# A change to a kernel

A Trainium2 kernel in raw Bass. Each change is traced through the code before it is run; then its result is given, and at the end why.

## The inputs

The reference program's inputs, by name, type and shape:

~~~text
x: float32 [16, 128, 256]
ctx_2048: float32 [16, 128, 256]
mask_BxS2_bk0: bool [16, 128]
L0_attn_ln_g: float32 [256]
L0_attn_ln_b: float32 [256]
L0_attn_Wq: float32 [256, 256]
L0_attn_bq: float32 [256]
L0_attn_Wk: float32 [256, 256]
L0_attn_bk: float32 [256]
L0_attn_Wv: float32 [256, 256]
L0_attn_bv: float32 [256]
L0_attn_Wo: float32 [256, 256]
L0_attn_bo: float32 [256]
L0_xattn_norm_w: float32 [256]
L0_xattn_wq: float32 [256, 256]
L0_xattn_wk: float32 [256, 256]
L0_xattn_wv: float32 [256, 256]
L0_xattn_wo: float32 [256, 256]
L0_xattn_wg: float32 [256, 256]
L0_ffn_gate_w: float32 [8, 256]
L0_ffn_wd: float32 [8, 64, 256]
L0_ffn_bd: float32 [8, 64]
L0_ffn_wu: float32 [8, 256, 64]
L0_ffn_bu: float32 [8, 256]
L0_ffn_ws_d: float32 [64, 256]
L0_ffn_bs_d: float32 [64]
L0_ffn_ws_u: float32 [256, 64]
L0_ffn_bs_u: float32 [256]
~~~

## The kernel

This version passes the check below. Parts that the changes do not touch are left out, as marked.

~~~python
import concourse.bass as bass
from concourse import mybir
from contextlib import ExitStack
F32 = mybir.dt.float32
BF16 = mybir.dt.bfloat16
U8 = mybir.dt.uint8
ALU = mybir.AluOpType
ACT = mybir.ActivationFunctionType
AX = mybir.AxisListType
NB = 16
P = 128
D = 256
KC = D // P
NH = 16
DH = D // NH
NR = 4
NE = 8
BD = 64
EC = NE * BD // P
SCALE = DH ** -0.5
BIG = -1.0e30
EPS_LN = 1e-5
EPS_RMS = 1e-6
def decoder_layer(nc, x, ctx_in, mask, cols_in, rows_in, wa_in, wo_a_in, wb_in, wdn_in, wup_in, wsu_in,
                  bsd_in, out):
    es = ExitStack()
    with es:
        def sb(name, shape, dt=F32):
            return es.enter_context(nc.sbuf_tensor(name, shape, dt))
        def sem(name):
            return es.enter_context(nc.semaphore(name))
        identf = sb("identf", [P, P])
        identb = sb("identb", [P, P], BF16)
        ones = sb("ones", [P, P])
        onesb = sb("onesb", [P, P], BF16)
        neg_half, eps_ln, eps_rms = (sb(n, [P, 1]) for n in ("neg_half", "eps_ln", "eps_rms"))
        causal = sb("causal", [P, P], BF16)
        head_row = sb("head_row", [P, NH, P], BF16)
        parity = sb("parity", [P, 2])
        expert_row = sb("expert_row", [P, EC, P], BF16)
        wa = sb("wa", [P, KC, 3, D])
        wo_a = sb("wo_a", [P, KC, D])
        wb = sb("wb", [P, KC, 5, D])
        wdn = sb("wdn", [P, KC, NE * BD + BD + NE])
        wup = sb("wup", [P, EC, D])
        wsu = sb("wsu", [P, D])
# ... lines 47 to 52 left out
        rows = sb("rows", [1, 2, D])
        bvb = sb("bvb", [P, KC, P])
# ... lines 55 to 57 left out
        valid = sb("valid", [P, NB])
# ... lines 59 to 66 left out
        q_a, q_b = (sb(n, [P, KC, 2, P]) for n in ("q_a", "q_b"))
        k_a, k_b = (sb(n, [P, KC, P]) for n in ("k_a", "k_b"))
# ... lines 69 to 75 left out
        nmt_a, nmt_b = (sb(n, [P, P], BF16) for n in ("nmt_a", "nmt_b"))
# ... lines 77 to 79 left out
        y_a, y_b, y_c = (sb(n, [P, D]) for n in ("y_a", "y_b", "y_c"))
# ... lines 81 to 85 left out
        x2_b = sb("x2_b", [P, D])
        o_out = [sb(f"o_out{i}", [P, D]) for i in range(2)]
        st_x, st_a, st_b, st_c = (sb(n, [P, 6]) for n in ("st_x", "st_a", "st_b", "st_c"))
        mv_x, mv_a, mv_b, mv_c = (sb(n, [P, 2]) for n in ("mv_x", "mv_a", "mv_b", "mv_c"))
        ve_x, ve_a, ve_b, ve_c = (sb(n, [P, 1]) for n in ("ve_x", "ve_a", "ve_b", "ve_c"))
        rs_x, rs_a, rs_b, rs_c = (sb(n, [P, 1]) for n in ("rs_x", "rs_a", "rs_b", "rs_c"))
# ... lines 92 to 100 left out
        comb3_t = sb("comb3_t", [P, P], BF16)
        h = sb("h", [P, EC, P])
        hs = sb("hs", [P, P])
        hc = sb("hc", [P, EC, P])
        S = es.enter_context(nc.psum_tensor("S", [P, NR, 2, 2, P], F32))
        G = [es.enter_context(nc.psum_tensor(f"G{i}", [P, 512], F32)) for i in range(4)]
        m_in, vec_in, wa_ld, wo_ld, wb_ld, wc_ld = (sem(n) for n in "m_in vec_in wa_ld wo_ld wb_ld wc_ld".split())
        x_ld = [sem(f"x_ld{i}") for i in range(2)]
        c_ld = [sem(f"c_ld{i}") for i in range(2)]
        out_st = [sem(f"out_st{i}") for i in range(2)]
        k_pool, k_fill, k_dve, k_pe, k_ready = (sem(n) for n in "k_pool k_fill k_dve k_pe k_ready".split())
        (xn_mv, xn_ve, xn_rs, xn_ok, xbo_ok, t1_mm, t1_sb, qa_mm, ka_mm, qa_sb, ka_sb, v_mm, v_sb, sma_mm, nma_ok,
         mta_mm, mta_sb, sta_mm, ea_ok, em_ok, sa_mm, oa_mm, oa_sb, woa_mm, ya_ok, mva_ok, vea_ok, rsa_ok,
         rm1, rm2, rm3, rma_ok, xr_ok) = (sem(n) for n in (
             "xn_mv xn_ve xn_rs xn_ok xbo_ok t1_mm t1_sb qa_mm ka_mm qa_sb ka_sb v_mm v_sb sma_mm nma_ok "
             "mta_mm mta_sb sta_mm ea_ok em_ok sa_mm oa_mm oa_sb woa_mm ya_ok mva_ok vea_ok rsa_ok "
             "rm1 rm2 rm3 rma_ok xr_ok").split())
# ... lines 118 to 126 left out
        def wait(eng, signal, n):
            if isinstance(n, int):
                n = min(n, NB)
                if n <= 0:
                    return
            eng.wait_ge(signal, n)
        def schedule(eng, step):
            for s in (0, 1):
                step(s, s % 2)
            with eng.Fori(2, NB - 3, 2) as i:
                step(i, 0)
                step(i + 1, 1)
            for s in range(NB - 2, NB + 2):
                step(s, s % 2)
        def live(s, lag):
            return not isinstance(s, int) or 0 <= s - lag < NB
        block = es.enter_context(nc.Block())
        @block.sync
        def _(sp):
            def load_x(b, p):
                sp.dma_start(x_in[p][:, :], x[bass.ds(b, 1), :, :].rearrange("a t d -> (a t) d")).then_inc(x_ld[p], 16)
            def load_c(b, p):
                sp.dma_start(c_in[p][:, :], ctx_in[bass.ds(b, 1), :, :].rearrange("a t d -> (a t) d")).then_inc(c_ld[p], 16)
            load_x(0, 0)
            sp.dma_start(vecs[:, :], cols_in).then_inc(vec_in, 16)
            sp.dma_start(wa[:, :, :, :], wa_in).then_inc(wa_ld, 16)
            load_c(0, 0)
            load_x(1, 1)
            sp.dma_start(wb[:, :, :, :], wb_in).then_inc(wb_ld, 16)
            def step(s, p):
                if not isinstance(s, int) or s + 2 < NB:
                    wait(sp, xn_ok, s + 1)
                    wait(sp, xbo_ok, s + 1)
                    load_x(s + 2, p)
                if not isinstance(s, int) or s + 1 < NB:
                    sp.wait_ge(t1_mm, s + 1)
                    load_c(s + 1, 1 - p)
                if live(s, 2):
                    wait(sp, out_ok, s - 1)
                    sp.dma_start(out[bass.ds(s - 2, 1), :, :].rearrange("a t d -> (a t) d"),
                                 o_out[p][:, :]).then_inc(out_st[p], 16)
            schedule(sp, step)
            for p in range(2):
                sp.wait_ge(out_st[p], 16 * NB // 2)
        @block.gpsimd
        def _(pool):
            gp = nc.gpsimd
            gp.memset(identf[:, :], 0.0)
            gp.memset(identb[:, :], 0.0).then_inc(k_pool, 1)
            pool.wait_ge(k_pool, 1)
            gp.affine_select(out=identf[:, :], in_=identf[:, :], compare_op=ALU.not_equal, fill=1.0,
                             base=0, pattern=[[-1, P]], channel_multiplier=1)
            gp.affine_select(out=identb[:, :], in_=identb[:, :], compare_op=ALU.not_equal, fill=1.0,
                             base=0, pattern=[[-1, P]], channel_multiplier=1).then_inc(k_pool, 1)
            def patterns():
                gp.memset(causal[:, :], 0.0)
                gp.memset(head_row[:, :, :], 1.0)
                gp.memset(expert_row[:, :, :], 0.0).then_inc(k_pool, 1)
                pool.wait_ge(k_pool, 3)
                gp.affine_select(out=causal[:, :], in_=causal[:, :], compare_op=ALU.is_ge, fill=BIG,
                                 base=0, pattern=[[-1, P]], channel_multiplier=1)
                gp.affine_select(out=head_row[:, :, :], in_=head_row[:, :, :], compare_op=ALU.is_equal, fill=0.0,
                                 base=0, pattern=[[1, NH], [0, P]], channel_multiplier=-1)
                for part in range(3):
                    if part:
                        pool.wait_ge(k_pool, 3 + part)
                    last = gp.affine_select(out=expert_row[:, :, :].rearrange("e j (a b) -> e j a b", a=2),
                                            in_=expert_row[:, :, :].rearrange("e j (a b) -> e j a b", a=2),
                                            compare_op=ALU.not_equal, fill=0.5, base=NE * part,
                                            pattern=[[2, EC], [1, 2], [0, BD]], channel_multiplier=-1)
                    last.then_inc(k_pool, 1)
            def rstd(ve, mv, rs, mv_ok, ve_ok, rs_ok, n, eps):
                wait(pool, mv_ok, n)
                gp.tensor_tensor(ve[:, :], mv[:, 1:2], eps, ALU.add).then_inc(ve_ok, 1)
                wait(pool, ve_ok, n)
                gp.tensor_tensor(rs[:, :], ve[:, :], neg_half[:, :], ALU.pow).then_inc(rs_ok, 1)
            def first(n, p):
                rstd(ve_x, mv_x, rs_x, xn_mv, xn_ve, xn_rs, n, eps_ln[:, :])
                if isinstance(n, int) and n == 1:
                    patterns()
                    pool.wait_ge(k_ready, 1)
                wait(pool, ya_ok, n - 2)
                gp.tensor_tensor(x_bo[p][:, :], x_in[p][:, :], row_bc[:, 0, :], ALU.add).then_inc(xbo_ok, 1)
            pool.wait_ge(k_fill, 1)
            first(1, 0)
            def step(s, p):
                if not isinstance(s, int) or s + 1 < NB:
                    first(s + 2, 1 - p)
                if live(s, 0):
                    wait(pool, ob_mm, s - 1)
                    gp.tensor_copy(cols[p][:, :], key_cols[:, bass.ds(s, 1), :].rearrange("p a c -> p (a c)")).then_inc(col_ok, 1)
                    wait(pool, col_ok, s + 1)
                    gp.tensor_tensor(mdiag[p][:, :], identb[:, :], cols[p][:, 2:3].to_broadcast([P, P]), ALU.mult)
                if live(s, 2):
                    rstd(ve_b, mv_b, rs_b, mvb_ok, veb_ok, rsb_ok, s - 1, eps_ln[:, :])
                    wait(pool, x2_ok, s - 1)
                    wait(pool, yc_ok, s - 2)
                    gp.tensor_tensor(x2_b[:, :], x2[:, :], row_bc[:, 1, :], ALU.add).then_inc(x2b_ok, 1)
                if live(s, 0):
                    wait(pool, ea_ok, s + 1)
                    gp.tensor_tensor(den_b[p][:, 0::2, :], den_a[:, 0::2, :],
                                     cols[p][:, 1:2].unsqueeze(1).to_broadcast([P, 2, DH]), ALU.mult).then_inc(bm_ok, 1)
                    gp.affine_select(out=e_a[:, :, :, :, :].rearrange("p r c a q -> p (r c a) q"),
                                     in_=e_a[:, :, :, :, :].rearrange("p r c a q -> p (r c a) q"),
                                     compare_op=ALU.is_ge, fill=0.0, base=0, pattern=[[0, NH], [1, P]],
                                     channel_multiplier=-1).then_inc(em_ok, 1)
                if live(s, 2):
                    rstd(ve_c, mv_c, rs_c, mvc_ok, vec_ok, rsc_ok, s - 1, eps_ln[:, :])
                if live(s, 0):
                    rstd(ve_a, mv_a, rs_a, mva_ok, vea_ok, rsa_ok, s + 1, eps_ln[:, :])
                    wait(pool, rsa_ok, s + 1)
                    gp.tensor_tensor(rms[:, 0:1], mv_a[:, 1:2], rs_a[:, :], ALU.mult).then_inc(rm1, 1)
                    wait(pool, rm1, s + 1)
                    gp.tensor_tensor(rms[:, 1:2], rms[:, 0:1], rs_a[:, :], ALU.mult).then_inc(rm2, 1)
                    wait(pool, rm2, s + 1)
                    gp.tensor_tensor(rms[:, 2:3], rms[:, 1:2], eps_rms[:, :], ALU.add).then_inc(rm3, 1)
                    wait(pool, rm3, s + 1)
                    gp.tensor_tensor(rms[:, 3:4], rms[:, 2:3], neg_half[:, :], ALU.pow).then_inc(rma_ok, 1)
            schedule(pool, step)
        @block.scalar
        def _(act):
            ac = nc.scalar
            act.dma_start(mask_u8[:, :], mask).then_inc(m_in, 16)
            act.dma_start(rows[:, :, :], rows_in).then_inc(wo_ld, 16)
            act.dma_start(wo_a[:, :, :], wo_a_in).then_inc(wo_ld, 16)
            act.dma_start(bsd_col[:, :], bsd_in).then_inc(wc_ld, 16)
            act.dma_start(wdn[:, :, :], wdn_in).then_inc(wc_ld, 16)
            act.dma_start(wsu[:, :], wsu_in).then_inc(wc_ld, 16)
            act.dma_start(wup[:, :, :], wup_in).then_inc(wc_ld, 16)
            act.wait_ge(k_fill, 1)
            ac.activation(warm[:, :], eps_ln[:, :], ACT.Exp)
            act.wait_ge(vec_in, 16)
            def first_t(s):
                act.wait_ge(t1_mm, s + 1)
                if live(s, 0):
                    for k in range(KC):
                        last = ac.activation(t1[:, 0, k, :], G[2][:, k * P:(k + 1) * P], ACT.Identity,
                                             scale=g_col[:, k:k + 1], bias=b_col[:, k:k + 1])
                if live(s, 1):
                    last = ac.activation(t1[:, 1, :, :].rearrange("p k t -> p (k t)"), G[2][:, 256:512], ACT.Copy)
                last.then_inc(t1_sb, 1)
            def keys_a(n):
                wait(act, ka_mm, n)
                for c in range(KC):
                    last = ac.activation(k_a[:, c, :], G[1][:, c * P:(c + 1) * P], ACT.Identity,
                                         bias=bk_col[:, c:c + 1])
                last.then_inc(ka_sb, 1)
            first_t(0)
            keys_a(1)
            def step(s, p):
                A, B, B2 = live(s, 0), live(s, 1), live(s, 2)
                if isinstance(s, int) and s == 1:
                    act.wait_ge(wc_ld, 64)
                if A or B:
                    act.wait_ge(v_mm, s + 1)
                if A:
                    wait(act, oa_mm, s)
                    last = ac.activation(v_a[:, :, 0::2, :], G[0][:, 0:256].rearrange("p (a b d) -> p a b d", b=2, d=DH), ACT.Copy)
                if B:
                    wait(act, bm_ok, s)
# ... lines 287 to 291 left out
                if B:
# ... lines 293 to 298 left out
                    wait(act, kb_mm, s)
                    ac.activation(k_b[:, :, :].rearrange("p c t -> p (c t)"), G[0][:, 0:256], ACT.Copy).then_inc(kb_sb, 1)
                if A:
                    wait(act, mta_mm, s + 1)
                    ac.activation(nmt_a[0:NH, :], S[0:NH, 0, 0, 0, 0:64].bitcast(BF16), ACT.Copy).then_inc(mta_sb, 1)
                if live(s + 1, 0) or live(s + 1, 1):
                    first_t(s + 1)
                if B2:
                    wait(act, ty_mm, s - 1)
                    ac.activation(t2[:, 1, :, :].rearrange("p k t -> p (k t)"), G[1][:, 0:256], ACT.Copy).then_inc(ty_sb, 1)
                if B:
                    wait(act, gb_mm, s)
                    wait(act, zb_ok, s - 1)
                    ac.activation(gate[:, :], G[3][:, 0:256], ACT.Tanh, scale=0.5).then_inc(gate_ok, 1)
                if B2:
                    wait(act, dn2_mm, s - 1)
                    ac.activation(lg_t[BD:BD + NE, :], G[1][BD:BD + NE, 0:P], ACT.Copy).then_inc(lgt_sb, 1)
                    ac.activation(hs[0:BD, :], G[1][0:BD, 0:P], ACT.Gelu, bias=bsd_col[:, :])
                    wait(act, gap_ok, s - 1)
                    ac.activation(rth[:, :], gap[:, :], ACT.Tanh, scale=0.5).then_inc(rth_ok, 1)
                    wait(act, dn1_mm, s - 1)
                    for j in range(EC):
                        last = ac.activation(h[:, j, :], G[0][:, j * P:(j + 1) * P], ACT.Gelu, bias=bd_col[:, j:j + 1])
                    last.then_inc(h_ok, 1)
                    ac.activation(warm[:, :], eps_ln[:, :], ACT.Exp)
                if A:
                    wait(act, sta_mm, s + 1)
                    ac.activation(e_a[:, :, :, :, :].rearrange("p r c a q -> p (r c a q)"),
                                  S[:, :, :, :, :].rearrange("p r c a q -> p (r c a q)"), ACT.Exp,
                                  scale=SCALE).then_inc(ea_ok, 1)
                if live(s + 1, 0):
                    keys_a(s + 2)
                if B:
                    wait(act, mtb_mm, s)
                    ac.activation(nmt_b[0:NH, :], S[0:NH, 0, 0, 0, 0:64].bitcast(BF16), ACT.Copy).then_inc(mtb_sb, 1)
                    wait(act, stb_mm, s)
                    ac.activation(e_b[:, :, :, :, :].rearrange("p r c a q -> p (r c a q)"),
                                  S[:, :, :, :, :].rearrange("p r c a q -> p (r c a q)"), ACT.Exp,
                                  scale=SCALE, bias=cols[1 - p][:, 2:3]).then_inc(eb_ok, 1)
            schedule(act, step)
        @block.vector
        def _(dve):
            v = nc.vector
            def set_up():
                for k in range(KC):
                    v.tensor_scalar(bq_par[:, k, :], parity[:, :], bq_col[:, k:k + 1], None, ALU.mult)
                    v.tensor_scalar(bvb[:, k, :], ones[:, :], bv_col[:, k:k + 1], None, ALU.mult)
                dve.wait_ge(m_in, 16)
                v.tensor_copy(mask_f[:, :], mask_u8[:, :]).then_inc(k_dve, 1)
                dve.wait_ge(k_pe, 1)
                v.tensor_copy(valid[:, :], G[0][:, 0:NB]).then_inc(k_dve, 1)
                dve.drain()
                v.tensor_copy(key_cols[:, :, 0], valid[:, :])
                queries_a(1)
                dve.wait_ge(k_pe, 2)
                v.tensor_scalar(none_valid[:, :], G[2][:, 0:NB], 0.5, None, ALU.is_lt)
                dve.drain()
                v.tensor_tensor(key_cols[:, :, 1], none_valid[:, :], valid[:, :], ALU.max)
                dve.drain()
                v.tensor_scalar(key_cols[:, :, 2], key_cols[:, :, 1], -BIG, BIG, ALU.mult, ALU.add)
                v.tensor_copy(row_bc[:, :, :].rearrange("p a n -> p (a n)"), G[3][:, :]).then_inc(k_ready, 1)
            def stats(y, st, mv, mv_ok):
                v.bn_stats(st[:, :], y)
                dve.drain()
                v.bn_aggr(mv[:, :], st[:, :]).then_inc(mv_ok, 1)
            def first_norm(n, p, loaded):
                dve.wait_ge(x_ld[p], loaded)
                stats(x_in[p][:, :], st_x, mv_x, xn_mv)
                wait(dve, xn_rs, n)
                if not isinstance(n, int) or n > 1:
                    dve.wait_ge(t1_mm, n - 1)
                v.tensor_scalar(xn[:, :], x_in[p][:, :], mv_x[:, 0:1], rs_x[:, :], ALU.subtract, ALU.mult).then_inc(xn_ok, 1)
            def queries_a(n):
                wait(dve, qa_mm, n)
                wait(dve, sta_mm, n - 1)
                for c in range(KC):
                    for a in range(2):
                        last = v.tensor_scalar(q_a[:, c, a, :], G[3][:, c * P:(c + 1) * P], parity[:, a:a + 1],
                                               bq_par[:, c, a:a + 1], ALU.mult, ALU.add)
                last.then_inc(qa_sb, 1)
            for tile, value in ((eps_ln, EPS_LN), (eps_rms, EPS_RMS), (neg_half, -0.5), (ones, 1.0), (onesb, 1.0),
                                (comb3_t, 0.0), (hs, 0.0), (nmt_a, 0.0), (nmt_b, 0.0)):
# ... lines 381 to 386 left out
            v.memset(den_a[:, 1:2, :], 0.0).then_inc(k_fill, 1)
            dve.wait_ge(k_pool, 2)
            v.reduce_sum(parity[:, :], identf[:, :].rearrange("p (r a d) -> p a r d", a=2, d=DH), axis=AX.XY)
            first_norm(1, 0, 16)
            dve.wait_ge(vec_in, 16)
            set_up()
            def router(n):
# ... lines 394 to 398 left out
                dve.drain()
                v.tensor_tensor(gap[:, :], largest, second, ALU.subtract).then_inc(gap_ok, 1)
                v.tensor_scalar(is_second[:, :], lg[:, :], second, None, ALU.is_equal)
                v.tensor_tensor(above[:, :], largest, second, ALU.is_gt)
# ... lines 403 to 419 left out
                dve.drain()
                v.tensor_tensor(crest[:, :], comb[:, :], comb3[:, 0, :], ALU.subtract)
                dve.drain()
                v.tensor_copy(comb3[:, 1, :], crest[:, :])
                dve.drain()
                v.tensor_tensor(comb3[:, 2, :], crest[:, :], comb3[:, 1, :], ALU.subtract).then_inc(comb_ok, 1)
            def step(s, p):
                A, B, B2 = live(s, 0), live(s, 1), live(s, 2)
                def maxima_b():
                    wait(dve, smb_mm, s)
                    v.tensor_reduce(nm_b[:, :], S[:, :, :, :, :].rearrange("p r c a k -> p (r c a) k"),
                                    op=ALU.max, axis=AX.X, negate=True).then_inc(nmb_ok, 1)
                if live(s + 1, 0):
                    first_norm(s + 2, 1 - p, 8 * (s + 1) + 16 - 8 * (1 - p))
                if B2:
                    wait(dve, sb_mm, s - 1)
                    v.reciprocal(rec_b[:, :], G[1][:, 0:256])
                    dve.drain()
                    wait(dve, ob_mm, s - 1)
                    v.tensor_tensor(o_b[:, :, :].rearrange("p c t -> p (c t)"), G[3][:, 0:256], rec_b[:, :], ALU.mult).then_inc(ob_sb, 1)
                if A:
                    wait(dve, sma_mm, s + 1)
                    v.tensor_reduce(nm_a[:, :], S[:, :, :, :, :].rearrange("p r c a k -> p (r c a) k"),
                                    op=ALU.max, axis=AX.X, negate=True).then_inc(nma_ok, 1)
                if B2:
                    wait(dve, wob_mm, s - 1)
                    v.scalar_tensor_tensor(out=z_b[:, :], in0=gate[:, :], scalar=1.0, in1=G[1][:, 0:256],
                                           op0=ALU.add, op1=ALU.mult).then_inc(zb_ok, 1)
                    dve.drain()
                    v.scalar_tensor_tensor(out=y_b[:, :], in0=z_b[:, :], scalar=0.5, in1=x1[p][:, :],
                                           op0=ALU.mult, op1=ALU.add)
                    dve.drain()
                    stats(y_b[:, :], st_b, mv_b, mvb_ok)
                if B:
                    wait(dve, qb_mm, s)
                    for a in range(2):
                        last = v.tensor_scalar(q_b[:, :, a, :], G[3][:, 0:256].rearrange("p (c t) -> p c t", c=KC),
                                               parity[:, a:a + 1], None, ALU.mult)
                    last.then_inc(qb_sb, 1)
                if B2:
                    wait(dve, rsb_ok, s - 1)
                    wait(dve, x2b_ok, s - 2)
                    v.tensor_scalar(x2[:, :], y_b[:, :], mv_b[:, 0:1], rs_b[:, :], ALU.subtract, ALU.mult).then_inc(x2_ok, 1)
                if B and not A:
                    maxima_b()
                if B2:
                    router(s - 1)
                    wait(dve, ct_mm, s - 1)
                    v.tensor_copy(comb3_t[0:3 * NE, :], G[2][0:3 * NE, 0:64].bitcast(BF16))
                    v.tensor_scalar(hs[BD:BD + NE, :], G[2][0:NE, 64:192], 0.5, None, ALU.mult).then_inc(ct_sb, 1)
                if live(s + 1, 0):
                    queries_a(s + 2)
                if B2:
                    wait(dve, ce_mm, s - 1)
                    wait(dve, h_ok, s - 1)
                    v.tensor_tensor(hc[:, :, :].rearrange("p j t -> p (j t)"), h[:, :, :].rearrange("p j t -> p (j t)"),
                                    G[0][:, :], ALU.mult).then_inc(hc_ok, 1)
                if A and B:
                    maxima_b()
                if A:
                    wait(dve, sa_mm, s + 1)
                    v.reciprocal(rec_a[:, :], G[0][:, 0:256])
                    dve.drain()
                    wait(dve, oa_mm, s + 1)
                    v.tensor_tensor(o_a[:, :, :].rearrange("p c t -> p (c t)"), G[3][:, 0:256], rec_a[:, :], ALU.mult).then_inc(oa_sb, 1)
                if B2:
                    wait(dve, up_mm, s - 1)
                    wait(dve, x2b_ok, s - 1)
                    v.tensor_tensor(y_c[:, :], G[2][:, 0:256], x2_b[:, :], ALU.add).then_inc(yc_ok, 1)
                    dve.drain()
                    stats(y_c[:, :], st_c, mv_c, mvc_ok)
                    wait(dve, rsc_ok, s - 1)
                    if not isinstance(s, int) or s >= 4:
                        dve.wait_ge(out_st[p], 8 * s - 16 - 8 * p)
                    v.tensor_scalar(o_out[p][:, :], y_c[:, :], mv_c[:, 0:1], rs_c[:, :], ALU.subtract, ALU.mult).then_inc(out_ok, 1)
                if A:
                    wait(dve, woa_mm, s + 1)
                    wait(dve, xbo_ok, s + 1)
                    v.tensor_tensor(y_a[:, :], G[1][:, 0:256], x_bo[p][:, :], ALU.add).then_inc(ya_ok, 1)
                    dve.drain()
                    stats(y_a[:, :], st_a, mv_a, mva_ok)
                    wait(dve, rsa_ok, s + 1)
                    v.tensor_scalar(x1[p][:, :], y_a[:, :], mv_a[:, 0:1], rs_a[:, :], ALU.subtract, ALU.mult)
                    dve.drain()
                    wait(dve, rma_ok, s + 1)
                    v.tensor_scalar(xr[:, :], x1[p][:, :], rms[:, 3:4], None, ALU.mult).then_inc(xr_ok, 1)
            schedule(dve, step)
        @block.tensor
        def _(pe):
            mm = nc.tensor.matmul
            def project_t(dst, w, i, src, a):
                for m in range(KC):
                    for k in range(KC):
                        last = mm(dst[:, m * P:(m + 1) * P], w[:, k, i, m * P:(m + 1) * P], src[:, a, k, :],
                                  start=(k == 0), stop=(k == KC - 1))
                return last
            def project(dst, src, w, i):
                for k in range(KC):
                    last = mm(dst, src[:, k, :], w[:, k, i, :], start=(k == 0), stop=(k == KC - 1))
                return last
            def high(t):
                return t.bitcast(BF16)
            def scores_for_max(q, k, mask_l, mask_r):
                for r in range(NR):
                    mm(S[:, r, :, :, :].rearrange("p c a k -> p (c a) k"), mask_l,
                       mask_r.unsqueeze(1).to_broadcast([P, 4, P]), start=True, stop=False, skip_group_check=True)
                for c in range(KC):
                    for a in range(2):
                        for r in range(NR):
                            g = slice(32 * r, 32 * r + 32)
                            last = mm(S[:, r, c, a, :], high(q[g, c, a, :])[:, 1::2], high(k[g, c, :])[:, 1::2],
                                      start=False, stop=True, skip_group_check=True)
                return last
            def scores_t(q, k, nmt, c):
                for r in range(NR):
                    for a in range(2):
                        mm(S[:, r, c, a, :], head_row[:, 4 * r + 2 * c + a, :], nmt[:, :],
                           start=(c == 0 and a == 0), stop=False, skip_group_check=True)
                for r in range(NR):
                    g = slice(32 * r, 32 * r + 32)
                    last = mm(S[:, r, c, :, :], k[g, c, :], q[g, c, :, :], start=False, stop=True,
                              skip_group_check=True)
                return last
            def values(dst, v_, e):
                for c in range(KC):
                    for a in range(2):
                        for r in range(NR):
                            last = mm(dst[32 * r:32 * r + 32, c * P:(c + 1) * P],
                                      v_[:, 4 * c + r, a:a + 2, :].rearrange("p a d -> p (a d)"), e[:, r, c, a, :],
                                      start=(a == 0), stop=(a == 1))
                return last
            def sums(dst, e, den):
                for a in range(2):
                    for r in range(NR):
                        last = mm(dst[32 * r:32 * r + 32, 0:256].rearrange("p (c q) -> p c q", c=KC),
                                  den[:, a:a + 2, :].rearrange("p a d -> p (a d)"), e[:, r, :, a, :],
                                  start=(a == 0), stop=(a == 1))
                return last
            def turn(dst, src):
                for k in range(KC):
                    last = nc.tensor.transpose(dst[:, k * P:(k + 1) * P], src[:, k * P:(k + 1) * P], identf[:, :])
                return last
            def first_t(s, p):
                if live(s, 0):
                    wait(pe, xn_ok, s + 1)
                    last = turn(G[2][:, 0:256], xn)
                if live(s, 1):
                    pe.wait_ge(c_ld[1 - p], 8 * (s - 1) + 16 - 8 * (1 - p))
                    last = turn(G[2][:, 256:512], c_in[1 - p])
                last.then_inc(t1_mm, 1)
            def query_a(s):
                pe.wait_ge(t1_sb, s + 1)
                project_t(G[3][:, 0:256], wa, 0, t1, 0).then_inc(qa_mm, 1)
            def key_a(s):
                project_t(G[1][:, 0:256], wa, 1, t1, 0).then_inc(ka_mm, 1)
            pe.wait_ge(k_pool, 2)
            first_t(0, 0)
            pe.wait_ge(k_dve, 1)
            nc.tensor.transpose(G[0][:, 0:NB], mask_f[:, :], identf[0:NB, 0:NB]).then_inc(k_pe, 1)
            pe.wait_ge(wa_ld, 16)
            query_a(0)
            key_a(0)
            pe.wait_ge(k_dve, 2)
            mm(G[2][:, 0:NB], ones[:, :], valid[:, :], start=True, stop=True)
            pe.wait_ge(wo_ld, 32)
            pe.wait_ge(qa_sb, 1)
            mm(G[3][:, 0:D], ones[0:1, :], rows[:, 0, :], start=True, stop=False)
            for k in range(KC):
                mm(G[3][:, 0:D], bvb[:, k, :], wo_a[:, k, :], start=False, stop=(k == KC - 1))
            mm(G[3][:, D:2 * D], ones[0:1, :], rows[:, 1, :], start=True, stop=True).then_inc(k_pe, 1)
            pe.wait_ge(k_pool, 6)
            def step(s, p):
                A, B, B2 = live(s, 0), live(s, 1), live(s, 2)
                if isinstance(s, int) and s == 1:
                    pe.wait_ge(wb_ld, 16)
                    pe.wait_ge(wc_ld, 64)
                def maxima_b():
                    wait(pe, qb_sb, s)
                    wait(pe, kb_sb, s)
                    wait(pe, ea_ok, s + 1)
                    wait(pe, bm_ok, s)
                    scores_for_max(q_b, k_b, onesb[:, :], mdiag[1 - p][:, :]).then_inc(smb_mm, 1)
                def turn_maxima_b():
                    wait(pe, nmb_ok, s)
                    nc.tensor.transpose(S[0:NH, 0, 0, 0, 0:64].bitcast(BF16), nm_b[:, :], identb[:, :]).then_inc(mtb_mm, 1)
                if A or B:
                    pe.wait_ge(t1_sb, s + 1)
                    wait(pe, oa_sb, s)
                if A:
                    last = project(G[0][:, 0:256], t1[:, 0, :, :], wa, 2)
                if B:
                    last = project(G[0][:, 256:512], t1[:, 1, :, :], wb, 3)
                if A or B:
                    last.then_inc(v_mm, 1)
                if B:
                    wait(pe, yc_ok, s - 2)
                    wait(pe, k_ready, 1)
                    wait(pe, xr_ok, s)
                    turn(G[2][:, 0:256], xr).then_inc(tx_mm, 1)
                if B2:
                    wait(pe, eb_ok, s - 1)
                    wait(pe, ya_ok, s)
                    sums(G[1], e_b, den_b[p]).then_inc(sb_mm, 1)
                    wait(pe, oa_sb, s)
                    values(G[3], v_b[p], e_b).then_inc(ob_mm, 1)
                if A:
                    wait(pe, qa_sb, s + 1)
                    wait(pe, ka_sb, s + 1)
                    wait(pe, eb_ok, s - 1)
                    scores_for_max(q_a, k_a, identb[:, :], causal[:, :]).then_inc(sma_mm, 1)
                if B:
                    pe.wait_ge(v_sb, s + 1)
# ... lines 632 to 635 left out
                if B:
                    wait(pe, tx_sb, s)
                    wait(pe, ob_sb, s - 1)
                    wait(pe, oa_sb, s)
                    project_t(G[3][:, 0:256], wb, 0, t2, 0).then_inc(qb_mm, 1)
                if A:
                    wait(pe, nma_ok, s + 1)
                    nc.tensor.transpose(S[0:NH, 0, 0, 0, 0:64].bitcast(BF16), nm_a[:, :], identb[:, :]).then_inc(mta_mm, 1)
                if live(s + 1, 0) or live(s + 1, 1):
                    wait(pe, tx_sb, s)
                    if isinstance(s, int) and s == 0:
                        pe.wait_ge(k_ready, 1)
                    first_t(s + 1, 1 - p)
                if A:
# ... lines 650 to 657 left out
                if B:
                    wait(pe, qb_sb, s)
                    project(G[3][:, 0:256], t2[:, 0, :, :], wb, 1).then_inc(gb_mm, 1)
                if B2:
                    wait(pe, ty_sb, s - 1)
                    for k in range(KC):
                        last = mm(G[1][0:BD + NE, 0:P], wdn[:, k, NE * BD:], t2[:, 1, k, :], start=(k == 0), stop=(k == KC - 1))
                    last.then_inc(dn2_mm, 1)
                    wait(pe, kb_sb, s)
                    for j in range(EC):
                        if j == 2:
                            wait(pe, lgt_sb, s - 1)
                            pe.wait_ge(t1_sb, min(s + 2, NB + 1) if isinstance(s, int) else s + 2)
                            wait(pe, tx_sb, s)
                            mm(G[2][:, 0:NE], lg_t[BD:BD + NE, :], identf[BD:BD + NE, BD:BD + NE],
                               start=True, stop=True).then_inc(lt_mm, 1)
                        for k in range(KC):
                            last = mm(G[0][:, j * P:(j + 1) * P], wdn[:, k, j * P:(j + 1) * P], t2[:, 1, k, :],
                                      start=(k == 0), stop=(k == KC - 1))
                    last.then_inc(dn1_mm, 1)
                if A:
                    scores_t(q_a, k_a, nmt_a, 1).then_inc(sta_mm, 1)
                if live(s + 1, 0):
                    wait(pe, gate_ok, s)
                    query_a(s + 1)
                if B and not A:
                    turn_maxima_b()
                    wait(pe, mtb_sb, s)
                    scores_t(q_b, k_b, nmt_b, 0)
                if B2:
                    wait(pe, comb_ok, s - 1)
                    nc.tensor.transpose(G[2][0:NE, 64:192], comb[:, :], identf[:, :])
                    nc.tensor.transpose(G[2][0:3 * NE, 0:64].bitcast(BF16), comb3[:, :, :].rearrange("p a e -> p (a e)"),
                                        identb[:, :]).then_inc(ct_mm, 1)
                if B and not A:
                    scores_t(q_b, k_b, nmt_b, 1).then_inc(stb_mm, 1)
                if live(s + 1, 0):
                    wait(pe, h_ok, s - 1)
                    key_a(s + 1)
                if B2:
                    wait(pe, ct_sb, s - 1)
                    wait(pe, h_ok, s - 1)
                    for j in range(EC):
                        last = mm(G[0][:, j * P:(j + 1) * P], expert_row[:, j, :], comb3_t[:, :], start=True, stop=True)
                    last.then_inc(ce_mm, 1)
                if A and B:
                    maxima_b()
                if B2:
                    wait(pe, hc_ok, s - 1)
                    mm(G[2][:, 0:256], hs[:, :], wsu[:, :], start=True, stop=False)
                    for j in range(EC):
                        last = mm(G[2][:, 0:256], hc[:, j, :], wup[:, j, :], start=False, stop=(j == EC - 1))
                    last.then_inc(up_mm, 1)
                if A:
                    wait(pe, em_ok, s + 1)
                    wait(pe, hc_ok, s - 1)
                    wait(pe, v_sb, s + 1)
                    wait(pe, kb_sb, s)
                    sums(G[0], e_a, den_a).then_inc(sa_mm, 1)
                if A and B:
                    turn_maxima_b()
                if A:
                    wait(pe, qa_sb, s + 2)
                    wait(pe, gate_ok, s)
                    values(G[3], v_a, e_a).then_inc(oa_mm, 1)
                if A and B:
                    wait(pe, mtb_sb, s)
                    scores_t(q_b, k_b, nmt_b, 0)
                if A:
                    wait(pe, oa_sb, s + 1)
                    wait(pe, ka_sb, s + 2)
                    for k in range(KC):
                        last = mm(G[1][:, 0:256], o_a[:, k, :], wo_a[:, k, :], start=(k == 0), stop=(k == KC - 1))
                    last.then_inc(woa_mm, 1)
                if A and B:
                    scores_t(q_b, k_b, nmt_b, 1).then_inc(stb_mm, 1)
            schedule(pe, step)
_OUT = ((NB, P, D), "float32")
def kernel(x, ctx_2048, mask_BxS2_bk0, L0_attn_ln_g, L0_attn_ln_b, L0_attn_Wq, L0_attn_bq, L0_attn_Wk,
# ... lines 737 to 742 left out
    A = np.asarray
    def k_rows(*ws):
        w = np.concatenate(ws, axis=1)
        return w.reshape(-1, P, w.shape[1]).transpose(1, 0, 2)
    def columns(*vs):
        return np.concatenate([A(v).reshape(-1, P) for v in vs]).T
# ... lines 749 to 765 left out
    for name, a in laid_out:
        a = np.ascontiguousarray(a)
        arrays[f"in_{name}"] = a
        args.append(nc.dram_tensor(f"in_{name}", a.shape, mybir.dt.from_np(a.dtype), kind="ExternalInput").ap())
    out = nc.dram_tensor("out", _OUT[0], mybir.dt.from_np(np.dtype(_OUT[1])), kind="ExternalOutput").ap()
# ... lines 771 to 774 left out
~~~

## The check

Each version is built for the chip and then run in the instruction-level simulator with its race detector on. The run must end, and the outputs must be finite and agree with the reference within bounds. A version can fail by a data race, a semaphore race, a deadlock, NaN or inf, wrong values, a read of memory that it has not written, or a refusal by the build. The simulator fills memory that was never written with NaN and refuses most reads of bytes that still belong to an earlier tile. The race detector takes semaphore waits and drains, with what follows from them, as order. Queue order serves between TensorE's matmuls and transposes, except in the row-tile case below; on another engine it does not order a compute instruction's write after an earlier compute instruction's read, whatever the distance. It also counts as data races, when nothing orders them, two engines on one PSUM bank and 32-partition quadrant, reads included; two matmuls from different row tiles of one tiling mode into one bank and quadrant; and two Pool instructions in which different Q7 cores both read or both write the same 16 partitions, the cores being counted from each operand's start partition. A wait on an engine's compute instruction covers its earlier compute instructions. Most reads of SBUF or PSUM bytes last written under another tensor's name are refused, padding included.

## Change 1, to the kernel above

~~~diff
--- before.py
+++ after.py
@@ -104,7 +104,8 @@
         hc = sb("hc", [P, EC, P])
         S = es.enter_context(nc.psum_tensor("S", [P, NR, 2, 2, P], F32))
         G = [es.enter_context(nc.psum_tensor(f"G{i}", [P, 512], F32)) for i in range(4)]
-        m_in, vec_in, wa_ld, wo_ld, wb_ld, wc_ld = (sem(n) for n in "m_in vec_in wa_ld wo_ld wb_ld wc_ld".split())
+        m_in, vec_in, wa_ld, wv_ld, wo_ld, wb_ld, wc_ld = (
+            sem(n) for n in "m_in vec_in wa_ld wv_ld wo_ld wb_ld wc_ld".split())
         x_ld = [sem(f"x_ld{i}") for i in range(2)]
         c_ld = [sem(f"c_ld{i}") for i in range(2)]
         out_st = [sem(f"out_st{i}") for i in range(2)]
@@ -149,7 +150,8 @@
                 sp.dma_start(c_in[p][:, :], ctx_in[bass.ds(b, 1), :, :].rearrange("a t d -> (a t) d")).then_inc(c_ld[p], 16)
             load_x(0, 0)
             sp.dma_start(vecs[:, :], cols_in).then_inc(vec_in, 16)
-            sp.dma_start(wa[:, :, :, :], wa_in).then_inc(wa_ld, 16)
+            sp.dma_start(wa[:, :, 0:2, :], wa_in[:, :, 0:2, :]).then_inc(wa_ld, 16)
+            sp.dma_start(wa[:, :, 2, :], wa_in[:, :, 2, :]).then_inc(wv_ld, 16)
             load_c(0, 0)
             load_x(1, 1)
             sp.dma_start(wb[:, :, :, :], wb_in).then_inc(wb_ld, 16)
@@ -200,18 +202,22 @@
                 gp.tensor_tensor(ve[:, :], mv[:, 1:2], eps, ALU.add).then_inc(ve_ok, 1)
                 wait(pool, ve_ok, n)
                 gp.tensor_tensor(rs[:, :], ve[:, :], neg_half[:, :], ALU.pow).then_inc(rs_ok, 1)
-            def first(n, p):
+            def rstd_x(n):
                 rstd(ve_x, mv_x, rs_x, xn_mv, xn_ve, xn_rs, n, eps_ln[:, :])
-                if isinstance(n, int) and n == 1:
-                    patterns()
-                    pool.wait_ge(k_ready, 1)
+            def residual(n, p):
                 wait(pool, ya_ok, n - 2)
                 gp.tensor_tensor(x_bo[p][:, :], x_in[p][:, :], row_bc[:, 0, :], ALU.add).then_inc(xbo_ok, 1)
             pool.wait_ge(k_fill, 1)
-            first(1, 0)
+            rstd_x(1)
+            patterns()
             def step(s, p):
-                if not isinstance(s, int) or s + 1 < NB:
-                    first(s + 2, 1 - p)
+                if live(s + 1, 0):
+                    rstd_x(s + 2)
+                if isinstance(s, int) and s == 0:
+                    pool.wait_ge(k_ready, 1)
+                    residual(1, 0)
+                if live(s + 1, 0):
+                    residual(s + 2, 1 - p)
                 if live(s, 0):
                     wait(pool, ob_mm, s - 1)
                     gp.tensor_copy(cols[p][:, :], key_cols[:, bass.ds(s, 1), :].rearrange("p a c -> p (a c)")).then_inc(col_ok, 1)
@@ -275,6 +281,9 @@
             keys_a(1)
             def step(s, p):
                 A, B, B2 = live(s, 0), live(s, 1), live(s, 2)
+                def turned_maxima_b():
+                    wait(act, mtb_mm, s)
+                    ac.activation(nmt_b[0:NH, :], S[0:NH, 0, 0, 0, 0:64].bitcast(BF16), ACT.Copy).then_inc(mtb_sb, 1)
                 if isinstance(s, int) and s == 1:
                     act.wait_ge(wc_ld, 64)
                 if A or B:
@@ -316,6 +325,8 @@
                     ac.activation(hs[0:BD, :], G[1][0:BD, 0:P], ACT.Gelu, bias=bsd_col[:, :])
                     wait(act, gap_ok, s - 1)
                     ac.activation(rth[:, :], gap[:, :], ACT.Tanh, scale=0.5).then_inc(rth_ok, 1)
+                    if B and not A:
+                        turned_maxima_b()
                     wait(act, dn1_mm, s - 1)
                     for j in range(EC):
                         last = ac.activation(h[:, j, :], G[0][:, j * P:(j + 1) * P], ACT.Gelu, bias=bd_col[:, j:j + 1])
@@ -328,9 +339,9 @@
                                   scale=SCALE).then_inc(ea_ok, 1)
                 if live(s + 1, 0):
                     keys_a(s + 2)
+                if B and A:
+                    turned_maxima_b()
                 if B:
-                    wait(act, mtb_mm, s)
-                    ac.activation(nmt_b[0:NH, :], S[0:NH, 0, 0, 0, 0:64].bitcast(BF16), ACT.Copy).then_inc(mtb_sb, 1)
                     wait(act, stb_mm, s)
                     ac.activation(e_b[:, :, :, :, :].rearrange("p r c a q -> p (r c a q)"),
                                   S[:, :, :, :, :].rearrange("p r c a q -> p (r c a q)"), ACT.Exp,
@@ -350,6 +361,7 @@
                 dve.drain()
                 v.tensor_copy(key_cols[:, :, 0], valid[:, :])
                 queries_a(1)
+            def set_up_rows():
                 dve.wait_ge(k_pe, 2)
                 v.tensor_scalar(none_valid[:, :], G[2][:, 0:NB], 0.5, None, ALU.is_lt)
                 dve.drain()
@@ -425,6 +437,23 @@
                 v.tensor_tensor(comb3[:, 2, :], crest[:, :], comb3[:, 1, :], ALU.subtract).then_inc(comb_ok, 1)
             def step(s, p):
                 A, B, B2 = live(s, 0), live(s, 1), live(s, 2)
+                def add_c(n):
+                    wait(dve, up_mm, n)
+                    wait(dve, x2b_ok, n)
+                    v.tensor_tensor(y_c[:, :], G[2][:, 0:256], x2_b[:, :], ALU.add).then_inc(yc_ok, 1)
+                    dve.drain()
+                    stats(y_c[:, :], st_c, mv_c, mvc_ok)
+                def norm_c(n, p):
+                    wait(dve, rsc_ok, n)
+                    if not isinstance(n, int) or n >= 3:
+                        dve.wait_ge(out_st[p], 8 * n - 8 - 8 * p)
+                    v.tensor_scalar(o_out[p][:, :], y_c[:, :], mv_c[:, 0:1], rs_c[:, :], ALU.subtract, ALU.mult).then_inc(out_ok, 1)
+                def queries_b():
+                    wait(dve, qb_mm, s)
+                    for a in range(2):
+                        last = v.tensor_scalar(q_b[:, :, a, :], G[3][:, 0:256].rearrange("p (c t) -> p c t", c=KC),
+                                               parity[:, a:a + 1], None, ALU.mult)
+                    last.then_inc(qb_sb, 1)
                 def maxima_b():
                     wait(dve, smb_mm, s)
                     v.tensor_reduce(nm_b[:, :], S[:, :, :, :, :].rearrange("p r c a k -> p (r c a) k"),
@@ -441,21 +470,25 @@
                     wait(dve, sma_mm, s + 1)
                     v.tensor_reduce(nm_a[:, :], S[:, :, :, :, :].rearrange("p r c a k -> p (r c a) k"),
                                     op=ALU.max, axis=AX.X, negate=True).then_inc(nma_ok, 1)
+                if isinstance(s, int) and s == 0:
+                    set_up_rows()
+                if B2 and not B:
+                    add_c(s - 2)
                 if B2:
                     wait(dve, wob_mm, s - 1)
                     v.scalar_tensor_tensor(out=z_b[:, :], in0=gate[:, :], scalar=1.0, in1=G[1][:, 0:256],
                                            op0=ALU.add, op1=ALU.mult).then_inc(zb_ok, 1)
+                    if B and not A:
+                        queries_b()
                     dve.drain()
                     v.scalar_tensor_tensor(out=y_b[:, :], in0=z_b[:, :], scalar=0.5, in1=x1[p][:, :],
                                            op0=ALU.mult, op1=ALU.add)
                     dve.drain()
                     stats(y_b[:, :], st_b, mv_b, mvb_ok)
-                if B:
-                    wait(dve, qb_mm, s)
-                    for a in range(2):
-                        last = v.tensor_scalar(q_b[:, :, a, :], G[3][:, 0:256].rearrange("p (c t) -> p c t", c=KC),
-                                               parity[:, a:a + 1], None, ALU.mult)
-                    last.then_inc(qb_sb, 1)
+                if B and A:
+                    queries_b()
+                if B2 and not B:
+                    norm_c(s - 2, 1 - p)
                 if B2:
                     wait(dve, rsb_ok, s - 1)
                     wait(dve, x2b_ok, s - 2)
@@ -482,16 +515,9 @@
                     dve.drain()
                     wait(dve, oa_mm, s + 1)
                     v.tensor_tensor(o_a[:, :, :].rearrange("p c t -> p (c t)"), G[3][:, 0:256], rec_a[:, :], ALU.mult).then_inc(oa_sb, 1)
-                if B2:
-                    wait(dve, up_mm, s - 1)
-                    wait(dve, x2b_ok, s - 1)
-                    v.tensor_tensor(y_c[:, :], G[2][:, 0:256], x2_b[:, :], ALU.add).then_inc(yc_ok, 1)
-                    dve.drain()
-                    stats(y_c[:, :], st_c, mv_c, mvc_ok)
-                    wait(dve, rsc_ok, s - 1)
-                    if not isinstance(s, int) or s >= 4:
-                        dve.wait_ge(out_st[p], 8 * s - 16 - 8 * p)
-                    v.tensor_scalar(o_out[p][:, :], y_c[:, :], mv_c[:, 0:1], rs_c[:, :], ALU.subtract, ALU.mult).then_inc(out_ok, 1)
+                if B2 and (A or not B):
+                    add_c(s - 1)
+                    norm_c(s - 1, p)
                 if A:
                     wait(dve, woa_mm, s + 1)
                     wait(dve, xbo_ok, s + 1)
@@ -579,17 +605,21 @@
             pe.wait_ge(wa_ld, 16)
             query_a(0)
             key_a(0)
-            pe.wait_ge(k_dve, 2)
-            mm(G[2][:, 0:NB], ones[:, :], valid[:, :], start=True, stop=True)
-            pe.wait_ge(wo_ld, 32)
-            pe.wait_ge(qa_sb, 1)
-            mm(G[3][:, 0:D], ones[0:1, :], rows[:, 0, :], start=True, stop=False)
-            for k in range(KC):
-                mm(G[3][:, 0:D], bvb[:, k, :], wo_a[:, k, :], start=False, stop=(k == KC - 1))
-            mm(G[3][:, D:2 * D], ones[0:1, :], rows[:, 1, :], start=True, stop=True).then_inc(k_pe, 1)
-            pe.wait_ge(k_pool, 6)
+            def set_up_rows():
+                pe.wait_ge(k_dve, 2)
+                pe.wait_ge(t1_sb, 1)
+                mm(G[2][:, 0:NB], ones[:, :], valid[:, :], start=True, stop=True)
+                pe.wait_ge(wo_ld, 32)
+                mm(G[3][:, 0:D], ones[0:1, :], rows[:, 0, :], start=True, stop=False)
+                for k in range(KC):
+                    mm(G[3][:, 0:D], bvb[:, k, :], wo_a[:, k, :], start=False, stop=(k == KC - 1))
+                mm(G[3][:, D:2 * D], ones[0:1, :], rows[:, 1, :], start=True, stop=True).then_inc(k_pe, 1)
             def step(s, p):
                 A, B, B2 = live(s, 0), live(s, 1), live(s, 2)
+                if isinstance(s, int) and s == 0:
+                    pe.wait_ge(wv_ld, 16)
+                    pe.wait_ge(k_dve, 2)
+                    pe.wait_ge(k_pool, 6)
                 if isinstance(s, int) and s == 1:
                     pe.wait_ge(wb_ld, 16)
                     pe.wait_ge(wc_ld, 64)
@@ -599,6 +629,13 @@
                     wait(pe, ea_ok, s + 1)
                     wait(pe, bm_ok, s)
                     scores_for_max(q_b, k_b, onesb[:, :], mdiag[1 - p][:, :]).then_inc(smb_mm, 1)
+                def up(n):
+                    wait(pe, ct_sb, n)
+                    mm(G[2][:, 0:256], hs[:, :], wsu[:, :], start=True, stop=False)
+                    wait(pe, hc_ok, n)
+                    for j in range(EC):
+                        last = mm(G[2][:, 0:256], hc[:, j, :], wup[:, j, :], start=False, stop=(j == EC - 1))
+                    last.then_inc(up_mm, 1)
                 def turn_maxima_b():
                     wait(pe, nmb_ok, s)
                     nc.tensor.transpose(S[0:NH, 0, 0, 0, 0:64].bitcast(BF16), nm_b[:, :], identb[:, :]).then_inc(mtb_mm, 1)
@@ -611,6 +648,13 @@
                     last = project(G[0][:, 256:512], t1[:, 1, :, :], wb, 3)
                 if A or B:
                     last.then_inc(v_mm, 1)
+                if A and not B2:
+                    wait(pe, qa_sb, s + 1)
+                    wait(pe, ka_sb, s + 1)
+                    wait(pe, ea_ok, s)
+                    scores_for_max(q_a, k_a, identb[:, :], causal[:, :]).then_inc(sma_mm, 1)
+                if isinstance(s, int) and s == 0:
+                    set_up_rows()
                 if B:
                     wait(pe, yc_ok, s - 2)
                     wait(pe, k_ready, 1)
@@ -622,7 +666,9 @@
                     sums(G[1], e_b, den_b[p]).then_inc(sb_mm, 1)
                     wait(pe, oa_sb, s)
                     values(G[3], v_b[p], e_b).then_inc(ob_mm, 1)
-                if A:
+                if B2 and not B:
+                    up(s - 2)
+                if A and B2:
                     wait(pe, qa_sb, s + 1)
                     wait(pe, ka_sb, s + 1)
                     wait(pe, eb_ok, s - 1)
@@ -665,7 +711,7 @@
                     last.then_inc(dn2_mm, 1)
                     wait(pe, kb_sb, s)
                     for j in range(EC):
-                        if j == 2:
+                        if j == (2 if A else 1):
                             wait(pe, lgt_sb, s - 1)
                             pe.wait_ge(t1_sb, min(s + 2, NB + 1) if isinstance(s, int) else s + 2)
                             wait(pe, tx_sb, s)
@@ -702,12 +748,8 @@
                     last.then_inc(ce_mm, 1)
                 if A and B:
                     maxima_b()
-                if B2:
-                    wait(pe, hc_ok, s - 1)
-                    mm(G[2][:, 0:256], hs[:, :], wsu[:, :], start=True, stop=False)
-                    for j in range(EC):
-                        last = mm(G[2][:, 0:256], hc[:, j, :], wup[:, j, :], start=False, stop=(j == EC - 1))
-                    last.then_inc(up_mm, 1)
+                if B2 and (A or not B):
+                    up(s - 1)
                 if A:
                     wait(pe, em_ok, s + 1)
                     wait(pe, hc_ok, s - 1)
~~~

### Trace

1. The hunks, in order.
 - Semaphore `wv_ld` is added. The `wa` load is split into planes 0:2 (`wa_ld`) and plane 2 (`wv_ld`).
 - Pool: `first` becomes `rstd_x` and `residual`. The `k_ready` wait moves into step 0.
 - ACT: the `nmt_b` copy moves ahead of the `dn1_mm` wait when B and not A.
 - DVE: the tail of `set_up` becomes `set_up_rows`, run in step 0. `add_c`, `norm_c` and `queries_b` are factored out and moved in the last steps.
 - PE: the row set-up moves into step 0, after V and the A scores. The scores move earlier for s=0,1. `up(n)` issues the `hs` matmul before the `hc_ok` wait. `up(15)` moves from step 16 to step 17. The logits matmul moves to j==1 without A.

2. Which steps are affected? A holds for s=0..15, B for 1..16, B2 for 2..17. Thus "A and not B2" means s=0,1; "B and not A" means s=16; "B2 and not B" means s=17. The loop covers 2..13 with all three live, and both flags are Python values there. In the loop `up(s-1)`, `add_c(s-1)` and `norm_c(s-1,p)` keep their places. The store wait `8*n-8-8*p` with n=s-1 equals the old `8*s-16-8*p`, and n>=3 is s>=4.

3. Is every plane of `wa` loaded before use? `query_a(0)` and `key_a(0)` use planes 0 and 1 after `pe.wait_ge(wa_ld, 16)`. Plane 2 is first read by `project(..., wa, 2)` in step 0, after `pe.wait_ge(wv_ld, 16)`. Each DMA has its own semaphore, as the Trainium skill's DMA page wants for loads in flight together. The construction of `wa_in` is left out; its full load is `wa[:, :, :, :]`, so both slices have matching shapes.

4. Does the prologue deadlock? Pool runs `rstd_x(1)`, `patterns()` (`k_pool` 3 to 6) and `rstd_x(2)`, then waits `k_ready`. DVE needs `xn_rs` 2 in `first_norm(2, 1, 16)`; Pool supplies it before its `k_ready` wait. `x_ld[1]` comes from the preamble `load_x(1, 1)`. DVE then needs `sma_mm` 1. PE gives it after `k_dve` 2, `k_pool` 6, `qa_sb` 1 and `ka_sb` 1, all produced before either engine's step-0 stall. PE then issues the rows and `k_pe` 2. DVE finishes nma and runs `set_up_rows`, giving `k_ready` 1. PE waits `k_ready` only before `first_t(1)`, after the mta transpose whose `nma_ok` precedes `set_up_rows`. No cycle forms.

5. Are the prologue's PSUM banks safe?
 - G[0]: DVE reads `G[0][:, 0:NB]` into `valid`; V writes G[0] after `k_dve` 2.
 - G[2]: ACT reads t1(0); the none-valid matmul follows `pe.wait_ge(t1_sb, 1)`. The next writer, `first_t(1)`, follows `k_ready`, which sits on the `row_bc` copy, a DVE instruction after the last DVE read of G[2].
 - G[3]: the removed `qa_sb` 1 wait reappears as `wait(pe, qa_sb, s + 1)` in the scores just before. `query_a(1)` comes after `k_ready` in PE order.
 - Row tiles: the one-row `ones[0:1, :]` matmul and the 32-row score matmuls use different banks (G[3], S). No new pair of row tiles meets in one bank.

6. Can Pool overwrite `ve_x` or `rs_x` while they are read? `rstd_x(2)` waits `xn_mv` 2. DVE increments that after waiting `xn_rs` 1 and issuing the xn read of `rs_x`, so both reads are covered. `residual(1,0)` and `residual(2,1)` read `x_in` after Pool has waited `xn_mv` 1 and 2, each behind the matching `x_ld` wait. `load_x(2,0)` waits `xbo_ok` 1. `key_cols` and `row_bc` are read after `k_ready`.

7. Scores at s=1: is S free? `wait(pe, ea_ok, s)` gives 1, the exp of step 0, the last S reader. Stage B has not used S. `qa_sb` 2 and `ka_sb` 2 come from step-0 `queries_a(2)` and `keys_a(2)`, with no dependence on step 1. DVE rewrites `nm_a` after `sma_mm` 2, behind the transpose that read it.

8. `up(n)` in the loop: `hs[0:BD]` comes from an ACT Gelu without an increment, and `hc_ok` no longer precedes its read. What orders it? The ce block has `wait(pe, h_ok, s - 1)`, later on ACT than that Gelu. The DVE half has `ct_sb`. Writing G[2] columns 0:256 needs the ct reads finished (`ct_sb`) and the t1 reads finished (`t1_sb` s+2, waited at the logits). Both hold.

9. Step 16 on DVE: z_b, then `queries_b()` waiting `qb_mm` 16. PE reaches qb after `tx_sb` 16, `ob_sb` 15 and `oa_sb`. `ob_sb` 15 is before z_b on DVE. Lines 632 to 635, 650 to 657 and 287 to 298 are left out. The printed qb needs no y_b or x2 result. The later drain still separates z_b from y_b. `q_b`'s old readers precede `qb_mm` 16 on PE.

10. Step 16 on ACT: rth (`gap_ok` 15), then `mtb_mm` 16, then `dn1_mm` 15. Is there a circle? PE issues dn2, the logits and all of dn1 before `turn_maxima_b`, which waits `nmb_ok` 16. DVE does `maxima_b` before the router. PE waits `mtb_sb` before `comb_ok`. ACT gives `rth_ok` before the `nmt_b` copy, so a router wait on `rth_ok` can be met. `h_ok` is wanted only later by PE. The old readers of `nmt_b` are behind `mtb_mm` 16. The logits at j==1 need `lgt_sb`, given after dn2 alone, and `t1_sb` 17, given by `first_t(16)` in step 15.

11. Moving `up(15)` leaves Pool in step 16 at `rstd(... mvc_ok ..., s - 1)`, waiting `mvc_ok` 15 until DVE step 17. Does DVE need Pool before that? `add_c(15)` needs `up_mm` 15 and `x2b_ok` 15; Pool gave the latter earlier in step 16. PE step 17 needs `eb_ok` 16, `ya_ok` (clamped to 16), `ct_sb` 15 and `hc_ok` 15, all from step 16 or before. o_b(16) on DVE needs sums and values, which precede `up(15)`. After `mvc_ok` 15, Pool does rs_c, then `rstd_b(16)` on `mvb_ok` 16, given by DVE before `norm_c(15, 0)`. No cycle.

12. Are the buffers intact across the deferral? `hs`, `hc` and G[0] are rewritten in step 17 only after `dn2_mm` 16, `ct_mm` 16 or `ce_mm` 16, or by PE after `up(15)`'s `hc_ok` 15 wait. `x2_b` is rewritten after `yc_ok` 15. `y_c` and `mv_c` of batch 15 are read by `norm_c(15)` before the router's drains and `add_c(16)`. `o_out[0]` waits for 8*15-8 = 112, its seven earlier stores. SP step 16 stores it on `out_ok` 15.

13. G[2] at step 17: the logits matmul of 16 overwrites columns that `add_c(15)` reads, with no printed `yc_ok` 15 wait on PE. Is it a race? The preceding dn2 waits `ty_sb` 16. ACT copies the turned x2 only after `ty_mm`. That turn must read the batch-16 x2, released by `x2_ok` 16, which DVE issues after `add_c(15)`. The turn itself lies in lines left out; the data chain through them is unchanged, and waiting on a later DVE instruction covers the earlier read.

14. Weighing: no fault was found. The riskiest new access is `add_c(15)` reading G[2] in step 17 beside the next logits write; it closes through `x2_ok` 16 and `wait(pe, ty_sb, s - 1)`. Next is the early `hs` read, closed by `wait(pe, h_ok, s - 1)`. The forecast is a pass, with residual doubt from the unseen wob, ty and stage-B lines.

Verdict before the run: it passes the check (chance of passing: 86 in 100).

### Result

The version passed the check.

## Why change 1 passed

A near version failed with a semaphore race:

~~~text
SemaphoreRace: PE (I-1346) waits for semaphore $102 wa_ld >= 16, which can be met by SP (I-54) (incremented it to 16) and also by SP (I-55) (incremented it to 32): on hardware the wait may pass after either.
~~~

From that version to this one:

~~~diff
--- before.py
+++ after.py
@@ -105,5 +105,6 @@
         S = es.enter_context(nc.psum_tensor("S", [P, NR, 2, 2, P], F32))
         G = [es.enter_context(nc.psum_tensor(f"G{i}", [P, 512], F32)) for i in range(4)]
-        m_in, vec_in, wa_ld, wo_ld, wb_ld, wc_ld = (sem(n) for n in "m_in vec_in wa_ld wo_ld wb_ld wc_ld".split())
+        m_in, vec_in, wa_ld, wv_ld, wo_ld, wb_ld, wc_ld = (
+            sem(n) for n in "m_in vec_in wa_ld wv_ld wo_ld wb_ld wc_ld".split())
         x_ld = [sem(f"x_ld{i}") for i in range(2)]
         c_ld = [sem(f"c_ld{i}") for i in range(2)]
@@ -151,5 +152,5 @@
             sp.dma_start(vecs[:, :], cols_in).then_inc(vec_in, 16)
             sp.dma_start(wa[:, :, 0:2, :], wa_in[:, :, 0:2, :]).then_inc(wa_ld, 16)
-            sp.dma_start(wa[:, :, 2, :], wa_in[:, :, 2, :]).then_inc(wa_ld, 16)
+            sp.dma_start(wa[:, :, 2, :], wa_in[:, :, 2, :]).then_inc(wv_ld, 16)
             load_c(0, 0)
             load_x(1, 1)
@@ -617,5 +618,5 @@
                 A, B, B2 = live(s, 0), live(s, 1), live(s, 2)
                 if isinstance(s, int) and s == 0:
-                    pe.wait_ge(wa_ld, 32)
+                    pe.wait_ge(wv_ld, 16)
                     pe.wait_ge(k_dve, 2)
                     pe.wait_ge(k_pool, 6)
~~~

The easiest place to break is the split load of `wa`. Two DMAs now fill it, and PE needs planes 0 and 1 first, plane 2 later.

The near version put both DMAs on `wa_ld` and kept the early wait for 16. Its message says that PE's wait for `wa_ld >= 16` could be met by SP (I-54) or by SP (I-55). The rule that decides is the checker's, shown in that message: an increment that a wait does not count, but that could help to meet it in place of one it counts, must be ordered after that wait or after the increments it counts, and here the second DMA's increment is ordered after neither. The Trainium skill's DMA page gives the chip side: a DMA's 16 is made up of the increments of engines that finish independently, so two DMAs in flight on one semaphore can reach 16 before either has landed.

This version sends plane 2 to `wv_ld` with `.then_inc(wv_ld, 16)`, and step 0 waits `pe.wait_ge(wv_ld, 16)` before the V projection. `pe.wait_ge(wa_ld, 16)` then has one source and covers `query_a(0)` and `key_a(0)`.

The moved work also holds on the printed lines. `up(n)` reads `hs` before `wait(pe, hc_ok, n)`, but after the expert block's `wait(pe, h_ok, s - 1)`, whose increment comes later on ACT than the Gelu into `hs`.

The trace in hindsight. The forecast was right. Step 3 decided it: one semaphore for each of the two `wa` loads, each waited for before its planes are read. It did not work out the shared-semaphore failure, but it named the property that prevents it.

Step 4 is false in "PE waits `k_ready` only before `first_t(1)`": stage B also has `wait(pe, k_ready, 1)`, from s=1 on. The step-0 wait comes first, so the conclusion stands.

Steps 9 and 13 rested partly on left-out lines, step 13 on the unseen turn of x2. The pass settles in the simulator its doubt about `add_c(15)` against the logits write to `G[2]`, and the doubts about the wob, ty and stage-B lines. Nothing here was run on a chip.

To carry over. When one load is split into two DMAs so that part of it can be used early, check that the early wait's semaphore is incremented by the first DMA alone, or by the second only in order after that wait or after the first DMA's increment, and that the second part has a wait before its first read.
